# A change to a kernel

A Trainium2 kernel in raw Bass. Each change is traced through the code before it is run; then its result is given, and at the end why.

## The inputs

From the reference program:

~~~python
kernel_name = 'mk_gnn_preln_d1_gnn_r8_a7d820'
~~~

The reference program's inputs, by name, type and shape:

~~~text
x: float32 [18750, 64]
src: int32 [318750]
dst: int32 [318750]
edge_weight1: float32 [318750, 1]
L0_gnn_nbW0: float32 [64, 64]
L0_gnn_nbb0: float32 [64]
L0_gnn_selfW0: float32 [64, 64]
L0_gnn_selfb0: float32 [64]
L0_gnn_attW0: float32 [128, 1]
L0_gnn_attb0: float32 [1]
L0_gnn_nbW1: float32 [64, 64]
L0_gnn_nbb1: float32 [64]
L0_gnn_selfW1: float32 [64, 64]
L0_gnn_selfb1: float32 [64]
L0_gnn_attW1: float32 [128, 1]
L0_gnn_attb1: float32 [1]
~~~

## The kernel

This version passes the check below. Parts that the changes do not touch are left out, as marked.

~~~python
import concourse.bass as bass
from concourse import mybir
from contextlib import ExitStack
N, D, E = 18750, 64, 318750
P = 128
HI = -(-N // P)
NP = P * HI
CH = 8
SE = CH * P
RJ = 3
RP = -(-E // (SE * RJ))
NS = RP * RJ
NC = NS * CH
RW = RJ * SE
EP = NS * SE
PAD_ROW = NP
TABLE_ROWS = NP + P
GAMMA, ZETA = -0.45, 1.05
EPS_NOISE, EPS_DEG, EPS_LN = 1e-7, 1e-6, 1e-5
PIECES = 7
PH = HI // PIECES
PW = PH * D
# ... lines 23 to 29 stand in the diff
    row_d = nc.dram_tensor("row_d", (EP,), u16).ap()
# ... lines 31 to 37 stand in the diff
    tab_d = [[nc.dram_tensor(f"tab_d{L}_{k}", (TABLE_ROWS, D), f32).ap() for k in range(CH)] for L in range(2)]
    ctx = ExitStack()
    with ctx:
        def sb(name, shape, dt):
            return ctx.enter_context(nc.sbuf_tensor(name, shape, dt))
        def sem(name):
            return ctx.enter_context(nc.semaphore(name))
        cur = sb("cur", [P, HI * D], f32)
        work = sb("work", [P, HI * D], f32)
        rowf = sb("rowf", [P, NC], f32)
# ... lines 48 to 50 left out
        coli = sb("coli", [P, NC], i32)
        logit = sb("logit", [P, NC], f32)
        ga = sb("ga", [P, NC], f32)
        gb = sb("gb", [P, NC], f32)
        ones_lo = sb("ones_lo", [P, 2, SE], bf16)
        lo_bc = sb("lo_bc", [P, 2, SE], u16)
        row_bc = sb("row_bc", [P, 2, SE], u16)
# ... lines 58 to 64 stand in the diff
        trash = sb("trash", [P, 1], f32)
        ident = sb("ident", [P, P], f32)
        earlier = sb("earlier", [P, P], f32)
        W = [sb(f"W{L}", [D, 2 * D], f32) for L in range(2)]
        bias = [sb(f"bias{L}", [P, 1], f32) for L in range(2)]
        att = [sb(f"att{L}", [P, 2], f32) for L in range(2)]
        attb = [sb(f"attb{L}", [P, 1], f32) for L in range(2)]
        ab = sb("ab", [P, HI, 2], f32)
        abs3 = sb("abs3", [P, 3, 2, HI], bf16)
        abr = sb("abr", [P, 2, HI], f32)
# ... lines 75 to 98 stand in the diff
        B = [cur[0:RP, i * RW:(i + 1) * RW] for i in range(3)]
        U = [t[0:RP, 0:RW // 2].bitcast(u16) for t in (logit, ga, gb, rowf)]
        OB = [t[:, 0:2 * CH * HI].rearrange("p (h k n) -> p h k n", h=2, k=CH) for t in Y]
        OAw = [t[:, 2400:2400 + 2 * SE].rearrange("p (h k n) -> p h k n", h=2, k=CH) for t in Y]
        OA = [t[:, 4480:4480 + SE].bitcast(bf16).rearrange("p (h k n) -> p h k n", h=2, k=CH) for t in Y]
        s_pad, s_const, s_w, s_x = sem("s_pad"), sem("s_const"), sem("s_w"), sem("s_x")
        s_row, s_col, s_nz = sem("s_row"), sem("s_col"), sem("s_nz")
        s_u16, s_scr = sem("s_u16"), sem("s_scr")
# ... lines 107 to 113 stand in the diff
        s_oh = [sem("s_oh_r"), sem("s_oh_c")]
        s_g = [sem("s_g_r"), sem("s_g_c")]
        s_sel = [sem("s_sel_r"), sem("s_sel_c")]
        s_ob = sem("s_ob")
        s_oab, s_acm, s_R = sem("s_oab"), sem("s_acm"), sem("s_R")
        s_y, s_yd = sem("s_y"), sem("s_yd")
        s_oaw = sem("s_oaw")
        s_span, s_wide, s_local, s_basd, s_bases, s_bt, s_btd = (sem(n) for n in ("s_span", "s_wide", "s_local", "s_basd", "s_bases", "s_bt", "s_btd"))
        s_rl, s_cb, s_bw, s_cb2, s_yw = ([sem(f"{n}{h}") for h in range(2)] for n in ("s_rl", "s_cb", "s_bw", "s_cb2", "s_yw"))
        s_oc, s_ge, s_gev = sem("s_oc"), sem("s_ge"), sem("s_gev")
        s_zero = [sem("s_zero0"), sem("s_zero1")]
        s_rb = [sem("s_rb0"), sem("s_rb1")]
# ... lines 126 to 133 stand in the diff
        def steps(eng, n, body):
            body(0)
            with eng.Fori(1, n - 1) as i:
                body(i)
            body(n - 1)
        def rows_dma(eng, dram, tile, width, total, semaphore):
            full = total // width
            cut = full // 16 * 16
            for a, b in ((0, cut), (cut, full)):
# ... lines 143 to 151 stand in the diff
        def _(sp):
            sp.wait_ge(s_pad, 1)
            rows_dma(sp, src, A[0].bitcast(i32), RW, E, s_row)
            sp.wait_ge(s_pad, 2)
            rows_dma(sp, dst, A[1].bitcast(i32), RW, E, s_col)
            sp.wait_ge(s_pad, 3)
            rows_dma(sp, noise.rearrange("e o -> (e o)"), A[2], RW, E, s_nz)
            for L, (nbW, nbb, selfW, selfb, attW, attbias) in enumerate(params):
                sp.dma_start(W[L][:, 0:D], nbW).then_inc(s_w, 16)
                sp.dma_start(W[L][:, D:2 * D], selfW).then_inc(s_w, 16)
                sp.dma_start(bias[L][0:D, :], nbb.rearrange("(d o) -> d o", o=1)).then_inc(s_w, 16)
# ... lines 163 to 177 left out
            sp.dma_start(acc_d, cur[:, :]).then_inc(s_accd, 16)
# ... lines 179 to 181 left out
            is_local = sp.value_load(local[0:1, 0:1], min_val=0, max_val=1)
            def window(t):
                return sp.value_load(bases[0:1, bass.ds(t, 1)], min_val=0, max_val=NP - P)
            def spread(d, t):
                return d[bass.ds(t * SE, SE)].rearrange("(o f) -> o f", o=1).to_broadcast([P, SE])
# ... lines 187 to 193 stand in the diff
                        wait(sp, s_oh[t], base + i)
                        sp.dma_start(lo_bc[:, t, :], d[bass.ds(i * SE, SE)].rearrange("(o f) -> o f", o=1).to_broadcast([P, SE])).then_inc(s_lo[t], 16)
                def load_lo_local(i):
                    for h in range(2):
                        t = i * 2 + h
                        wait(sp, s_oh[0], base + t - 1)
                        sp.dma_start(lo_bc[:, h, :], spread(rlo_d, t)).then_inc(s_rl[h], 16)
# ... lines 201 to 207 stand in the diff
                    steps(sp, NS, load_lo)
                sp.wait_ge(s_y, L + 1)
                sp.dma_start(y_d[L].rearrange("(p f) d -> p (f d)", p=P), Y[L][:, :]).then_inc(s_yd, 16)
                def load_row(i):
                    for h in range(2):
                        wait(sp, s_sw, base + i * 2 + h - 1)
                        sp.dma_start(row_bc[:, h, :], row_d[bass.ds((i * 2 + h) * SE, SE)].rearrange("(o f) -> o f", o=1).to_broadcast([P, SE])).then_inc(s_rb[h], 16)
                def load_row_local(i):
                    for h in range(2):
                        t = i * 2 + h
                        wait(sp, s_sw, base + t - 1)
                        sp.dma_start(row_bc[:, h, :], spread(row_d, t)).then_inc(s_rb[h], 16)
                        wait(sp, s_oc, base + t - 1)
                        sp.dma_start(lo_bc[:, h, :], spread(crel_d, t)).then_inc(s_cb2[h], 16)
                        wait(sp, s_ge, base + t - 1)
                        sp.dma_start(yw[:, h, :], y_d[L][bass.ds(window(t), P), :]).then_inc(s_yw[h], 16)
                sp.wait_ge(s_yd, 16 * (L + 1))
                with sp.If(is_local):
                    steps(sp, NS // 2, load_row_local)
                with sp.Else():
                    steps(sp, NS // 2, load_row)
# ... lines 229 to 258 stand in the diff
            pool.iota(pid[:, :], [[0, 1]], base=0, channel_multiplier=1, allow_small_or_imprecise_dtypes=True).then_inc(s_const, 1)
            pool.iota(trash[:, :], [[0, 1]], base=NP, channel_multiplier=1, allow_small_or_imprecise_dtypes=True).then_inc(s_const, 1)
            pool.memset(ident[:, :], 0.0).then_inc(s_const, 1)
            pool.memset(earlier[:, :], 1.0).then_inc(s_const, 1)
            pool.memset(zero[:, :], 0.0).then_inc(s_const, 1)
# ... lines 264 to 270 left out
            pool.wait_ge(s_span, 2)
            pool.partition_all_reduce(wide[:, 1:2], wide[:, 0:1], P, bass.bass_isa.ReduceOp.max).then_inc(s_wide, 1)
            pool.wait_ge(s_local, 1)
            is_local = pool.value_load(local[0:1, 0:1], min_val=0, max_val=1)
            for L in range(2):
# ... lines 276 to 297 stand in the diff
                        for k in range(CH):
# ... lines 299 to 309 stand in the diff
        def _(act):
            def clear_tables(L):
                for k in range(CH):
                    t = tab_d[L][k].rearrange("(p r) d -> p (r d)", p=P)
# ... lines 314 to 354 stand in the diff
                def weigh(i):
                    for h in range(2):
                        t = i * 2 + h
                        act.wait_ge(s_oab, base + t + 1)
                        wait(act, s_acm, base + t - 1)
                        for k in range(CH):
                            act.activation(OAw[L][:, h, k, :], OA[L][:, h, k, :], ACT.Copy,
                                           scale=ga[:, bass.ds(t * CH + k, 1)]).then_inc(s_oaw, 1)
# ... lines 363 to 389 stand in the diff
            def link(ins):
                chained[0] += 1
                ins.then_inc(s_dve, 1)
                dve.wait_ge(s_dve, chained[0])
            dve.memset(A[0].bitcast(i32), PAD_ROW).then_inc(s_pad, 1)
            dve.memset(A[1].bitcast(i32), N - 1).then_inc(s_pad, 1)
            dve.memset(A[2], 0.5).then_inc(s_pad, 1)
            dve.memset(att[0][:, :], 0.0)
            dve.memset(att[1][:, :], 0.0).then_inc(s_pad, 1)
# ... lines 399 to 428 left out
            for a, d in enumerate(dest):
                dv = d[:, :].rearrange("q (p j k) -> q j k p", j=RJ, k=CH)
# ... lines 431 to 441 left out
            dve.tensor_scalar(ga[:, :], gb[:, :], EPS_NOISE, 1.0 - EPS_NOISE, ALU.max, ALU.min).then_inc(s_v2a, 1)
# ... lines 443 to 447 left out
            is_local = dve.value_load(local[0:1, 0:1], min_val=0, max_val=1)
            link(dve.memset(cur[96:P, :], 0.0))
            dve.sem_inc(s_split, 3)
            dve.wait_ge(s_x, 48)
            dve.wait_ge(s_const, 10)
# ... lines 453 to 459 stand in the diff
                link(dve.tensor_tensor(piece(work), piece(cur), s1.unsqueeze(2).to_broadcast([P, PH, D]), ALU.subtract))
                link(dve.tensor_tensor(sq, piece(work), piece(work), ALU.mult))
                dve.tensor_reduce(s0, sq, AX.X, ALU.add).then_inc(s_v2a, 1)
# ... lines 463 to 496 stand in the diff
                    dve.tensor_scalar(ones_lo[:, t, :], lo_bc[:, t, :], pid[:, 0:1], None, ALU.is_equal).then_inc(s_oh[t], 1)
                def select(t, i):
                    dve.wait_ge(s_g[t], base + i + 1)
                    wait(dve, s_sel[t], base + i)
                    for k in range(CH):
                        c = i * CH + k
                        ins = dve.scalar_tensor_tensor(
# ... lines 504 to 506 left out
                    ins.then_inc(s_sel[t], 1)
# ... lines 508 to 513 left out
                def row_one_hot(i, h):
                    dve.wait_ge(s_rl[h], (base // 2 + i + 1) * 16)
                    wait(dve, s_g[0], base + i * 2 + h - 1)
                    dve.tensor_scalar(ones_lo[:, h, :], lo_bc[:, h, :], pid[:, 0:1], None, ALU.is_equal).then_inc(s_oh[0], 1)
                def gather_local(i, last=False):
                    for h in range(2):
                        t = i * 2 + h
                        if not (last and h == 1):
# ... lines 522 to 528 stand in the diff
                            c = t * CH + k
                            ins = dve.scalar_tensor_tensor(
                                junk[0][:, k, :], iota[:, :], hif[:, bass.ds(c, 1)],
# ... lines 532 to 537 stand in the diff
                    with dve.Fori(1, NS // 2 - 1) as i:
                        gather_local(i)
                    gather_local(NS // 2 - 1, True)
                with dve.Else():
                    one_hot(0, 0)
                    with dve.Fori(0, NS - 1) as i:
                        gather(i)
                    gather(NS - 1, True)
                dve.wait_ge(s_sel[0], base + NS)
                dve.wait_ge(s_sel[1], base + NS)
# ... lines 548 to 555 left out
                def scatter(i):
                    for h in range(2):
                        t = i * 2 + h
                        wait(dve, s_acm, base + t - 1)
                        dve.tensor_tensor(OA[L][:, h, :, :], iota[:, 0:P].unsqueeze(1).to_broadcast([P, CH, P]),
                                          lof[:, bass.ds(t * CH, CH)].unsqueeze(2).to_broadcast([P, CH, P]), ALU.is_equal).then_inc(s_oab, 1)
                        dve.tensor_tensor(OB[L][:, h, :, :], iota[:, :].unsqueeze(1).to_broadcast([P, CH, HI]),
                                          hif[:, bass.ds(t * CH, CH)].unsqueeze(2).to_broadcast([P, CH, HI]), ALU.is_equal).then_inc(s_ob, 1)
                steps(dve, NS // 2, scatter)
                dve.wait_ge(s_R, L + 1)
                dve.tensor_scalar(abr[:, 0, :], psR[:, 0, 0:HI], EPS_DEG, None, ALU.add).then_inc(s_v2a, 1)
                dve.wait_ge(s_a2v, 4 + PIECES + 2 * L)
                link(dve.reciprocal(abr[:, 1, :], dinv[:, :]))
                link(dve.tensor_scalar(dinv[:, :], abr[:, 1, :], 0.0, 10.0, ALU.max, ALU.min))
# ... lines 570 to 593 stand in the diff
                        for k in range(CH):
                            ins = dve.tensor_scalar(Sw[:, h, k, :], row_bc[:, h, k * P:(k + 1) * P], rowf[:, bass.ds(c + k, 1)],
# ... lines 596 to 631 stand in the diff
            n = 0
            pe.wait_ge(s_split, 1)
            for a in (B[0], A[0], B[1], A[1], A[2]):
                for j in range(RJ):
                    for kk in range(2):
                        if n >= 6:
                            pe.wait_ge(s_tpe, n - 5)
                        for k in range(4):
                            f = (j * CH + kk * 4 + k) * P
                            ins = pe.transpose(psG[:, n % 6, k * RP:(k + 1) * RP], a[:, f:f + P], ident[0:RP, 0:RP])
                        ins.then_inc(s_tp, 1)
                        n += 1
            pe.wait_ge(s_w, 16 * 14)
            pe.wait_ge(s_local, 1)
# ... lines 646 to 673 stand in the diff
                        pe.wait_ge(s_oh[t], base + i + 1)
                        wait(pe, s_sel[t], base + i)
                        for k in range(CH):
                            for m in range(3):
                                ins = pe.matmul(psG[:, 3 * t + k // 3, (k % 3) * HI:(k % 3 + 1) * HI],
                                                ones_lo[:, t, k * P:(k + 1) * P], abs3[:, m, t, :], start=m == 0, stop=m == 2)
                        ins.then_inc(s_g[t], 1)
                def gather_local(i):
                    for h in range(2):
                        t = i * 2 + h
                        pe.wait_ge(s_oh[0], base + t + 1)
                        wait(pe, s_sel[0], base + t - 1)
                        for k in range(CH):
                            for m in range(3):
                                ins = pe.matmul(psG[:, 3 * h + k // 3, (k % 3) * HI:(k % 3 + 1) * HI],
                                                ones_lo[:, h, k * P:(k + 1) * P], abs3[:, m, 0, :], start=m == 0, stop=m == 2)
                        ins.then_inc(s_g[0], 1)
                        pe.wait_ge(s_oh[1], base + t + 1)
# ... lines 692 to 698 stand in the diff
                with pe.Else():
                    steps(pe, NS, gather)
                pe.wait_ge(s_sel[1], base + NS)
                pe.matmul(psR[:, 0, 0:HI], zero[:, 0:P], zero[:, 0:HI], start=True, stop=False)
                def scatter(i):
                    for h in range(2):
                        t = i * 2 + h
                        pe.wait_ge(s_ob, base + t + 1)
                        for k in range(CH):
                            pe.wait_ge(s_oaw, (base + t) * CH + k + 1)
                            ins = pe.matmul(psR[:, 0, 0:HI], OAw[L][:, h, k, :], OB[L][:, h, k, :], start=False, stop=False)
# ... lines 710 to 712 left out
                def body(i, by_window):
                    for h in range(2):
                        t = i * 2 + h
                        if by_window:
                            pe.wait_ge(s_oc, base + t + 1)
                            pe.wait_ge(s_yw[h], (base // 2 + i + 1) * 16)
                            wait(pe, s_gev, base + t - 1)
                            for k in range(CH):
                                ins = pe.matmul(psG[:, 2 + h, k * D:(k + 1) * D], OC[:, h, k * P:(k + 1) * P], yw[:, h, :], start=True, stop=True)
                            ins.then_inc(s_ge, 1)
                            pe.wait_ge(s_gev, base + t + 1)
                        else:
                            pe.wait_ge(s_gat[h], (base // 2 + i + 1) * 16 * CH)
                        pe.wait_ge(s_sw, base + t + 1)
                        wait(pe, s_mo, base + t - 1)
                        for k in range(CH):
                            ins = pe.matmul(psG[:, h, k * D:(k + 1) * D], Sw[:, h, k, :], G[:, h, k, :], start=True, stop=True)
                        ins.then_inc(s_pm, 1)
# ... lines 731 to 751 left out
~~~

## The check

Each version is built for the chip and then run in the instruction-level simulator with its race detector on. The run must end, and the outputs must be finite and agree with the reference within bounds. A version can fail by a data race, a semaphore race, a deadlock, NaN or inf, wrong values, a read of memory that it has not written, or a refusal by the build. The simulator fills memory that was never written with NaN and refuses most reads of bytes that still belong to an earlier tile.

## Change 1, to the kernel above

~~~diff
--- before.py
+++ after.py
@@ -23,7 +23,8 @@
 ZW = TABLE_ROWS * D // P // 8
 GH = 3
 NG = HI // GH
-assert HI % PIECES == 0 and HI % GH == 0 and NG % 2 == 1 and NS % 2 == 0
+GP = PH // GH
+assert HI % PIECES == 0 and PH % GH == 0 and GP % 2 == 1 and NS % 4 == 0
 def build(nc, x, src, dst, noise, params, out):
     f32, bf16, i32, u16 = mybir.dt.float32, mybir.dt.bfloat16, mybir.dt.int32, mybir.dt.uint16
     ALU, ACT, AX = mybir.AluOpType, mybir.ActivationFunctionType, mybir.AxisListType
@@ -31,7 +32,7 @@
     rlo_d = nc.dram_tensor("rlo_d", (EP,), u16).ap()
     crel_d = nc.dram_tensor("crel_d", (EP,), u16).ap()
     base_d = nc.dram_tensor("base_d", (NS,), i32).ap()
-    b_d = [nc.dram_tensor(f"b_d{L}", (NP, 1), f32).ap() for L in range(2)]
+    b_d = [nc.dram_tensor(f"b_d{L}", (NP, 3), bf16).ap() for L in range(2)]
     clo_d = nc.dram_tensor("clo_d", (EP,), u16).ap()
     acc_d = nc.dram_tensor("acc_d", (P, HI * D), f32).ap()
     y_d = [nc.dram_tensor(f"y_d{L}", (NP, D), f32).ap() for L in range(2)]
@@ -58,7 +59,7 @@
         Z = sb("Z", [P, CH * (P + HI)], f32)
         G = sb("G", [P, 2, CH, D], f32)
         Sw = sb("Sw", [P, 2, CH, P], f32)
-        Mo = sb("Mo", [P, 2, CH, D], f32)
+        Mo = work[:, 0:4 * CH * D].rearrange("p (u k d) -> p u k d", u=4, k=CH)
         zero = sb("zero", [P, ZW], f32)
         iota = sb("iota", [P, HI], f32)
         pid = sb("pid", [P, 1], f32)
@@ -75,24 +76,27 @@
         st = sb("st", [P, 2, PH], f32)
         eps = sb("eps", [P, 2], f32)
         dinv = sb("dinv", [P, HI], f32)
-        ridx = sb("ridx", [P, 2, CH], i32)
+        ridx = sb("ridx", [P, 4, CH], i32)
         cidx = sb("cidx", [P, 2, CH], i32)
         cnt = sb("cnt", [P, CH], f32)
         dtmp = sb("dtmp", [P, CH], f32)
         psG = ctx.enter_context(nc.psum_tensor("psG", [P, 6, 512], f32))
         psR = ctx.enter_context(nc.psum_tensor("psR", [P, 2, 512], f32))
-        bt = sb("bt", [P, HI], f32)
-        bw = sb("bw", [P, 2], f32)
+        bt = sb("bt", [P, HI, 3], bf16)
+        bw = sb("bw", [P, 2, 4], bf16)
         yw = sb("yw", [P, 2, D], f32)
         bases = sb("bases", [1, NS], i32)
         span = sb("span", [P, 3, RJ], f32)
         wide = sb("wide", [P, 2], f32)
         local = sb("local", [P, 1], i32)
+        OCb = Z[:, 0:SE].bitcast(bf16).rearrange("p (h n) -> p h n", h=2)
         OC = Z[:, 0:2 * SE].rearrange("p (h n) -> p h n", h=2)
         junk = [t.rearrange("p (k n) -> p k n", k=CH) for t in
                 (Sw[:, :, :, :].rearrange("p a k n -> p (a k n)")[:, 0:CH * HI], Z[:, 0:CH * HI])]
-        junk2 = sb("junk2", [P, CH, P], f32)
+        junk2 = work[:, 4 * CH * D:4 * CH * D + SE].rearrange("p (k n) -> p k n", k=CH)
         Xs = Z[:, 1536:1536 + 2 * GH * D].rearrange("p (s n) -> p s n", s=2)
+        hT = [Z[0:D, s * GH * P:(s + 1) * GH * P] for s in range(2)]
+        rT = [Z[:, (2 + s) * GH * P:(3 + s) * GH * P] for s in range(2)]
         X = [work, cur]
         Y = [cur, work]
         A = [work[0:RP, i * RW:(i + 1) * RW] for i in range(3)]
@@ -107,7 +111,7 @@
         s_split, s_tp, s_tpe = sem("s_split"), sem("s_tp"), sem("s_tpe")
         s_dve, s_v2a, s_a2v = sem("s_dve"), sem("s_v2a"), sem("s_a2v")
         s_acc, s_accd = sem("s_acc"), sem("s_accd")
-        s_stg = sem("s_stg")
+        s_stg, s_xp = sem("s_stg"), sem("s_xp")
         s_T, s_hT, s_mm, s_rT, s_sm, s_ab = (sem(n) for n in ("s_T", "s_hT", "s_mm", "s_rT", "s_sm", "s_ab"))
         s_abs, s_mask = sem("s_abs"), sem("s_mask")
         s_lo = [sem("s_lo_r"), sem("s_lo_c")]
@@ -126,8 +130,12 @@
         s_cnt, s_idx, s_sw, s_pm, s_mo = (sem(n) for n in ("s_cnt", "s_idx", "s_sw", "s_pm", "s_mo"))
         s_gat = [sem("s_gat0"), sem("s_gat1")]
         s_tab = [sem(f"s_tab{k}") for k in range(CH)]
-        s_tl = [sem("s_tl0"), sem("s_tl1")]
-        s_add, s_piece, s_outd = sem("s_add"), sem("s_piece"), [sem("s_outd0"), sem("s_outd1")]
+        s_tl = [sem(f"s_tl{k}") for k in range(4)]
+        s_accl, s_fin = sem("s_accl"), sem("s_fin")
+        s_add, s_piece, s_outd = sem("s_add"), sem("s_piece"), sem("s_outd")
+        slots = [tuple(range(u, min(u + 2, GP))) for u in range(0, GP, 2)]
+        def lag(u):
+            return 1 if u == 0 else 2
         def wait(eng, semaphore, value):
             if not isinstance(value, int) or value > 0:
                 eng.wait_ge(semaphore, value)
@@ -143,9 +151,6 @@
                 eng.dma_start(tile[a:b, 0:width], dram[a * width:b * width].rearrange("(p f) -> p f", f=width)).then_inc(semaphore, 16)
             rest = total - full * width
             eng.dma_start(tile[full:full + 1, 0:rest], dram[full * width:total].rearrange("(p f) -> p f", p=1)).then_inc(semaphore, 16)
-        def stored(i):
-            tail = (N - N // HI * HI) * D
-            return 16 * sum(2 + (j * PW < tail) for j in range(i % 2, i + 1, 2))
         xv = x.rearrange("n d -> (n d)")
         block = ctx.enter_context(nc.Block())
         @block.sync
@@ -187,7 +192,7 @@
             for L in range(2):
                 base = L * NS
                 sp.wait_ge(s_bt, L + 1)
-                sp.dma_start(b_d[L].rearrange("(p f) o -> p (f o)", p=P), bt[:, :]).then_inc(s_btd, 16)
+                sp.dma_start(b_d[L].rearrange("(p f) o -> p (f o)", p=P), bt[:, :, :].rearrange("p f o -> p (f o)")).then_inc(s_btd, 16)
                 sp.wait_ge(s_btd, 16 * (L + 1))
                 def load_lo(i):
                     for t, d in enumerate((rlo_d, clo_d)):
@@ -201,7 +206,7 @@
                         wait(sp, s_oh[1], base + t - 1)
                         sp.dma_start(row_bc[:, h, :], spread(crel_d, t)).then_inc(s_cb[h], 16)
                         wait(sp, s_g[1], base + t - 1)
-                        sp.dma_start(bw[:, h:h + 1], b_d[L][bass.ds(window(t), P), :]).then_inc(s_bw[h], 16)
+                        sp.dma_start(bw[:, h, 0:3], b_d[L][bass.ds(window(t), P), :]).then_inc(s_bw[h], 16)
                 with sp.If(is_local):
                     steps(sp, NS // 2, load_lo_local)
                 with sp.Else():
@@ -229,30 +234,15 @@
                 for k in range(CH):
                     sp.wait_ge(s_tab[k], 16 * NS * (L + 1))
                 sp.wait_ge(s_yd, 16 * (L + 1))
-                srcs = [tab_d[L][k][0:NP, :].rearrange("(p f) d -> p (f d)", p=P) for k in range(CH)] + [acc_d] * L
-                before = 0 if L == 0 else PIECES * CH
-                for i in range(PIECES):
-                    for k, s_ in enumerate(srcs):
-                        n = before + i * len(srcs) + k
-                        if n >= before + 2:
-                            sp.wait_ge(s_add, n - 1)
-                        sp.dma_start(work[:, (n % 2) * PW:(n % 2 + 1) * PW], s_[:, i * PW:(i + 1) * PW]).then_inc(s_tl[n % 2], 16)
+                def load_piece(i):
+                    for k in range(CH):
+                        wait(sp, s_add, (L * PIECES + i) * CH + k - 3)
+                        t = tab_d[L][k][0:NP, :].rearrange("(p f) d -> p (f d)", p=P)
+                        sp.dma_start(work[:, (k % 4) * PW:(k % 4 + 1) * PW], t[:, bass.ds(i * PW, PW)]).then_inc(s_tl[k % 4], 16)
                     if L == 1:
-                        sp.wait_ge(s_piece, i + 1)
-                        o = work[:, (2 + i % 2) * PW:(3 + i % 2) * PW]
-                        a, b = i * PW, (i + 1) * PW
-                        full = N // HI
-                        tail = (N - full * HI) * D
-                        ov = out.rearrange("n d -> (n d)")
-                        main = ov[0:full * HI * D].rearrange("(p f) -> p f", f=HI * D)
-                        cut = full // 16 * 16
-                        sp.dma_start(main[0:cut, a:b], o[0:cut, :]).then_inc(s_outd[i % 2], 16)
-                        sp.dma_start(main[cut:full, a:b], o[cut:full, :]).then_inc(s_outd[i % 2], 16)
-                        w = min(b, tail) - a
-                        if w > 0:
-                            sp.dma_start(ov[full * HI * D + a:full * HI * D + a + w].rearrange("(o f) -> o f", o=1), o[full:full + 1, 0:w]).then_inc(s_outd[i % 2], 16)
-            for i in (PIECES - 2, PIECES - 1):
-                sp.wait_ge(s_outd[i % 2], stored(i))
+                        wait(sp, s_piece, i)
+                        sp.dma_start(work[:, 5 * PW:6 * PW], acc_d[:, bass.ds(i * PW, PW)]).then_inc(s_accl, 16)
+                steps(sp, PIECES, load_piece)
         @block.gpsimd
         def _(pool):
             pool.iota(iota[:, :], [[1, HI]], base=0, channel_multiplier=0, allow_small_or_imprecise_dtypes=True).then_inc(s_const, 1)
@@ -276,22 +266,22 @@
                 base = L * NS
                 pool.wait_ge(s_yd, 16 * (L + 1))
                 pool.wait_ge(s_zero[L], 16 * CH * 8)
-                def add_messages(i, h):
-                    t = i * 2 + h
+                def add_messages(t, u):
                     pool.wait_ge(s_mo, base + t + 1)
                     for k in range(CH):
                         wait(pool, s_tab[k], (base + t) * 16)
                         pool.nop(nofuse=True)
                         pool.indirect_dma_start(
-                            out=tab_d[L][k], out_offset=bass.IndirectOffsetOnAxis(ap=ridx[:, h, k:k + 1], axis=0),
-                            in_=Mo[:, h, k, :], in_offset=None, compute_op=ALU.add).then_inc(s_tab[k], 16)
+                            out=tab_d[L][k], out_offset=bass.IndirectOffsetOnAxis(ap=ridx[:, u, k:k + 1], axis=0),
+                            in_=Mo[:, u, k, :], in_offset=None, compute_op=ALU.add).then_inc(s_tab[k], 16)
                 def body_local(i):
-                    for h in range(2):
-                        pool.wait_ge(s_idx, base + i * 2 + h + 1)
-                        add_messages(i, h)
+                    for u in range(4):
+                        pool.wait_ge(s_idx, base + i * 4 + u + 1)
+                        add_messages(i * 4 + u, u)
                 def body(i):
-                    for h in range(2):
-                        t = i * 2 + h
+                    for u in range(4):
+                        h = u % 2
+                        t = i * 4 + u
                         pool.wait_ge(s_idx, base + t + 1)
                         wait(pool, s_pm, base + t - 1)
                         pool.nop(nofuse=True)
@@ -299,11 +289,11 @@
                             pool.indirect_dma_start(
                                 out=G[:, h, k, :], out_offset=None, in_=y_d[L],
                                 in_offset=bass.IndirectOffsetOnAxis(ap=cidx[:, h, k:k + 1], axis=0)).then_inc(s_gat[h], 16)
-                        add_messages(i, h)
+                        add_messages(t, u)
                 with pool.If(is_local):
-                    steps(pool, NS // 2, body_local)
+                    steps(pool, NS // 4, body_local)
                 with pool.Else():
-                    steps(pool, NS // 2, body)
+                    steps(pool, NS // 4, body)
             for k in range(CH):
                 pool.wait_ge(s_tab[k], 16 * NS * 2)
         @block.scalar
@@ -314,41 +304,44 @@
                     for i in range(8):
                         act.dma_start(t[:, i * ZW:(i + 1) * ZW], zero[:, :]).then_inc(s_zero[L], 16)
             act.wait_ge(s_const, 8)
-            clear_tables(0)
             act.wait_ge(s_v2a, 1)
             act.activation(logit[:, :], ga[:, :], ACT.Ln).then_inc(s_a2v, 1)
             act.activation(gb[:, :], ga[:, :], ACT.Ln, bias=1.0, scale=-1.0).then_inc(s_a2v, 1)
-            for p_ in range(PIECES):
+            clear_tables(0)
+            def deviations(p_):
                 act.wait_ge(s_v2a, 2 + p_)
                 act.activation(st[:, 1, :], st[:, 0, :], ACT.Sqrt, bias=eps[:, 0:1], scale=1.0 / D).then_inc(s_a2v, 1)
+            deviations(0)
             act.wait_ge(s_w, 16 * 14)
             act.wait_ge(s_local, 1)
             is_local = act.value_load(local[0:1, 0:1], min_val=0, max_val=1)
             for L in range(2):
                 base = L * NS
-                def node_group(g, slot):
-                    n = L * NG + g
-                    hT = Z[0:D, slot * 384:(slot + 1) * 384]
-                    rT = Z[:, 768 + slot * 384:768 + (slot + 1) * 384]
-                    act.wait_ge(s_T, n + 1)
-                    act.activation(hT, psG[0:D, slot, 0:384], ACT.Copy).then_inc(s_hT, 1)
-                    act.wait_ge(s_mm, n + 1)
-                    wait(act, s_sm, n - 1)
-                    act.activation(rT, psG[:, 2 + slot, 0:384], ACT.Relu, bias=bias[L][:, 0:1]).then_inc(s_rT, 1)
-                def pair(i):
-                    for s in range(2):
-                        node_group(i * 2 + s, s)
-                steps(act, NG // 2, pair)
-                node_group(NG - 1, 0)
-                def col_values(i):
-                    for h in range(2):
-                        t = i * 2 + h
-                        act.wait_ge(s_g[1], base + t + 1)
-                        act.activation(gb[:, bass.ds(t * CH, CH)], psR[:, h, 0:CH], ACT.Copy).then_inc(s_sel[1], 1)
-                with act.If(is_local):
-                    steps(act, NS // 2, col_values)
-                with act.Else():
-                    act.nop()
+                def node_piece(p_):
+                    if L == 0 and (not isinstance(p_, int) or p_ + 1 < PIECES):
+                        deviations(p_ + 1)
+                    act.wait_ge(s_xp, L * PIECES + p_ + 1)
+                    for us in slots:
+                        for u in us:
+                            g = p_ * GP + u
+                            wait(act, s_T, L * NG + g + 1 - lag(u))
+                            act.activation(Xs[:, u % 2, :], X[L][:, bass.ds(g * (GH * D), GH * D)], ACT.Copy).then_inc(s_stg, 1)
+                        for u in us:
+                            act.wait_ge(s_T, L * NG + p_ * GP + u + 1)
+                            act.activation(hT[u % 2], psG[0:D, u % 2, 0:GH * P], ACT.Copy).then_inc(s_hT, 1)
+                        for u in us:
+                            n = L * NG + p_ * GP + u
+                            act.wait_ge(s_mm, n + 1)
+                            wait(act, s_sm, n + 1 - lag(u))
+                            act.activation(rT[u % 2], psG[:, 2 + u % 2, 0:GH * P], ACT.Relu, bias=bias[L][:, 0:1]).then_inc(s_rT, 1)
+                        for u in us:
+                            g = p_ * GP + u
+                            act.wait_ge(s_sm, L * NG + g + 1)
+                            act.activation(ab[:, bass.ds(g * GH, GH), :].rearrange("p h t -> p (h t)"),
+                                           psG[:, 4 + u % 2, 0:2 * GH], ACT.Copy).then_inc(s_ab, 1)
+                steps(act, PIECES, node_piece)
+                if L == 0:
+                    clear_tables(1)
                 act.wait_ge(s_v2a, 2 + PIECES + 2 * L)
                 act.activation(gb[:, :], ga[:, :], ACT.Sigmoid).then_inc(s_a2v, 1)
                 act.wait_ge(s_mask, L + 1)
@@ -363,27 +356,37 @@
                 steps(act, NS // 2, weigh)
                 act.wait_ge(s_v2a, 3 + PIECES + 2 * L)
                 act.activation(dinv[:, :], abr[:, 0, :], ACT.Sqrt).then_inc(s_a2v, 1)
-                if L == 0:
-                    clear_tables(1)
-                def messages(i, h):
-                    t = i * 2 + h
+                def messages(t, u):
                     act.wait_ge(s_pm, base + t + 1)
                     for k in range(CH):
-                        wait(act, s_tab[k], (base + t - 1) * 16)
-                    act.activation(Mo[:, h, :, :].rearrange("p k d -> p (k d)"), psG[:, h, :], ACT.Copy).then_inc(s_mo, 1)
+                        wait(act, s_tab[k], (base + t - 3) * 16)
+                    act.activation(Mo[:, u, :, :].rearrange("p k d -> p (k d)"), psG[:, u % 2, :], ACT.Copy).then_inc(s_mo, 1)
                 def body(i):
-                    for h in range(2):
-                        messages(i, h)
+                    for u in range(4):
+                        messages(i * 4 + u, u)
                 def body_local(i):
-                    for h in range(2):
-                        act.wait_ge(s_ge, base + i * 2 + h + 1)
-                        wait(act, s_pm, base + i * 2 + h - 1)
+                    for u in range(4):
+                        t, h = i * 4 + u, u % 2
+                        act.wait_ge(s_ge, base + t + 1)
+                        wait(act, s_pm, base + t - 1)
                         act.activation(G[:, h, :, :].rearrange("p k d -> p (k d)"), psG[:, 2 + h, :], ACT.Copy).then_inc(s_gev, 1)
-                        messages(i, h)
+                        messages(t, u)
                 with act.If(is_local):
-                    steps(act, NS // 2, body_local)
+                    steps(act, NS // 4, body_local)
                 with act.Else():
-                    steps(act, NS // 2, body)
+                    steps(act, NS // 4, body)
+            full = N // HI
+            cut = full // 16 * 16
+            flat = out.rearrange("n d -> (n d)")
+            main = flat[0:full * HI * D].rearrange("(p f) -> p f", f=HI * D)
+            def store_piece(i):
+                act.wait_ge(s_piece, i + 1)
+                for a, b in ((0, cut), (cut, full)):
+                    act.dma_start(main[a:b, bass.ds(i * PW, PW)], cur[a:b, bass.ds(i * PW, PW)]).then_inc(s_outd, 16)
+            steps(act, PIECES, store_piece)
+            tail = (N - full * HI) * D
+            act.dma_start(flat[full * HI * D:N * D].rearrange("(p f) -> p f", p=1), cur[full:full + 1, 0:tail]).then_inc(s_outd, 16)
+            act.wait_ge(s_outd, 16 * (2 * PIECES + 1))
         @block.vector
         def _(dve):
             chained = [0]
@@ -453,7 +456,7 @@
             for p_ in range(PIECES):
                 def piece(t):
                     return t[:, p_ * PW:(p_ + 1) * PW].rearrange("p (h d) -> p h d", d=D)
-                sq = Z[:, 0:PW].rearrange("p (h d) -> p h d", d=D)
+                sq = Sw[:, :, :, :].rearrange("p a k n -> p (a k n)")[:, 0:PW].rearrange("p (h d) -> p h d", d=D)
                 s0, s1 = st[:, 0, :], st[:, 1, :]
                 link(dve.tensor_reduce(s0, piece(cur), AX.X, ALU.add))
                 link(dve.tensor_scalar(s1, s0, 1.0 / D, None, ALU.mult))
@@ -463,34 +466,21 @@
                 dve.wait_ge(s_a2v, 3 + p_)
                 link(dve.reciprocal(s0, s1))
                 link(dve.tensor_tensor(piece(work), piece(work), s0.unsqueeze(2).to_broadcast([P, PH, D]), ALU.mult))
-                link(dve.tensor_scalar(piece(work), piece(work), 0.0, None, ALU.max))
+                dve.tensor_scalar(piece(work), piece(work), 0.0, None, ALU.max).then_inc(s_xp, 1)
+                dve.wait_ge(s_xp, p_ + 1)
                 link(dve.tensor_tensor(piece(cur), piece(cur), piece(work), ALU.add))
             dve.sem_inc(s_acc, 1)
             for L in range(2):
                 base = L * NS
-                def stage(g, slot):
-                    wait(dve, s_T, L * NG + g - 1)
-                    dve.tensor_copy(Xs[:, slot, :], X[L][:, bass.ds(g * (GH * D), GH * D)]).then_inc(s_stg, 1)
-                def node_group(g, slot):
-                    n = L * NG + g
-                    dve.wait_ge(s_sm, n + 1)
-                    dve.tensor_copy(ab[:, bass.ds(g * GH, GH), :], psG[:, 4 + slot, 0:2 * GH].rearrange("p (h t) -> p h t", t=2)).then_inc(s_ab, 1)
-                def pair(i):
-                    for s in range(2):
-                        stage(i * 2 + s, s)
-                    for s in range(2):
-                        node_group(i * 2 + s, s)
-                steps(dve, NG // 2, pair)
-                stage(NG - 1, 0)
-                node_group(NG - 1, 0)
                 dve.wait_ge(s_ab, NG * (L + 1))
-                dve.tensor_copy(bt[:, :], ab[:, :, 1]).then_inc(s_bt, 1)
                 abv = ab[:, :, :].rearrange("p h t -> p t h")
                 link(dve.tensor_copy(abs3[:, 0, :, :], abv))
                 link(dve.tensor_tensor(abr[:, :, :], abv, abs3[:, 0, :, :], ALU.subtract))
                 link(dve.tensor_copy(abs3[:, 1, :, :], abr[:, :, :]))
                 link(dve.tensor_tensor(abr[:, :, :], abr[:, :, :], abs3[:, 1, :, :], ALU.subtract))
                 dve.tensor_copy(abs3[:, 2, :, :], abr[:, :, :]).then_inc(s_abs, 1)
+                dve.wait_ge(s_abs, L + 1)
+                dve.tensor_copy(bt[:, :, :], abs3[:, :, 1, :].rearrange("p m h -> p h m")).then_inc(s_bt, 1)
                 def one_hot(t, i):
                     dve.wait_ge(s_lo[t], (base + i + 1) * 16)
                     wait(dve, s_g[t], base + i)
@@ -522,7 +512,7 @@
                             row_one_hot(i + h, 1 - h)
                         dve.wait_ge(s_cb[h], (base // 2 + i + 1) * 16)
                         wait(dve, s_g[1], base + t - 1)
-                        dve.tensor_scalar(OC[:, h, :], row_bc[:, h, :], pid[:, 0:1], None, ALU.is_equal).then_inc(s_oh[1], 1)
+                        dve.tensor_scalar(OCb[:, h, :], row_bc[:, h, :], pid[:, 0:1], None, ALU.is_equal).then_inc(s_oh[1], 1)
                         dve.wait_ge(s_g[0], base + t + 1)
                         wait(dve, s_sel[0], base + t)
                         for k in range(CH):
@@ -532,6 +522,9 @@
                                 psG[:, 3 * h + k // 3, (k % 3) * HI:(k % 3 + 1) * HI], ALU.is_equal, ALU.mult,
                                 accum_out=ga[:, bass.ds(c, 1)])
                         ins.then_inc(s_sel[0], 1)
+                        dve.wait_ge(s_g[1], base + t + 1)
+                        dve.tensor_reduce(gb[:, bass.ds(t * CH, CH)], psR[:, h, 0:3 * CH].rearrange("p (k m) -> p k m", m=3),
+                                          AX.X, ALU.add).then_inc(s_sel[1], 1)
                 with dve.If(is_local):
                     row_one_hot(0, 0)
                     gather_local(0)
@@ -570,24 +563,25 @@
                 dve.tensor_tensor(Y[L][:, :].rearrange("p (h d) -> p h d", d=D), X[L][:, :].rearrange("p (h d) -> p h d", d=D),
                                   dinv[:, :].unsqueeze(2).to_broadcast([P, HI, D]), ALU.mult).then_inc(s_y, 1)
                 def body(i, by_window):
-                    for h in range(2):
-                        t = i * 2 + h
+                    for u in range(4):
+                        t, h = i * 4 + u, u % 2
                         c = t * CH
                         wait(dve, s_idx, base + t)
-                        dve.wait_ge(s_rb[h], ((base // 2) + i + 1) * 16)
+                        dve.wait_ge(s_rb[h], (base // 2 + i * 2 + u // 2 + 1) * 16)
                         for k in range(CH):
                             dve.scalar_tensor_tensor(junk2[:, k, :], row_bc[:, h, k * P:(k + 1) * P], rowf[:, bass.ds(c + k, 1)],
                                                      earlier[:, :], ALU.is_equal, ALU.mult, accum_out=cnt[:, k:k + 1])
                         for k in range(CH):
-                            wait(dve, s_tab[k], (base + t - 1) * 16)
+                            wait(dve, s_tab[k], (base + t - 3) * 16)
+                        wait(dve, s_pm, base + t - 1)
                         dve.tensor_copy(cidx[:, h, :], coli[:, bass.ds(c, CH)])
                         dve.tensor_scalar(dtmp[:, :], rowf[:, bass.ds(c, CH)], -1.0, trash[:, 0:1], ALU.mult, ALU.add).then_inc(s_cnt, 1)
                         dve.wait_ge(s_cnt, (base + t) * 2 + 1)
                         dve.scalar_tensor_tensor(dtmp[:, :], cnt[:, :], 1.0, dtmp[:, :], ALU.min, ALU.mult).then_inc(s_cnt, 1)
                         dve.wait_ge(s_cnt, (base + t) * 2 + 2)
-                        dve.tensor_tensor(ridx[:, h, :], dtmp[:, :], rowf[:, bass.ds(c, CH)], ALU.add).then_inc(s_idx, 1)
+                        dve.tensor_tensor(ridx[:, u, :], dtmp[:, :], rowf[:, bass.ds(c, CH)], ALU.add).then_inc(s_idx, 1)
                         if by_window:
-                            dve.wait_ge(s_cb2[h], (base // 2 + i + 1) * 16)
+                            dve.wait_ge(s_cb2[h], (base // 2 + i * 2 + u // 2 + 1) * 16)
                             wait(dve, s_ge, base + t - 1)
                             dve.tensor_scalar(OC[:, h, :], lo_bc[:, h, :], pid[:, 0:1], None, ALU.is_equal).then_inc(s_oc, 1)
                         wait(dve, s_pm, base + t - 1)
@@ -596,36 +590,37 @@
                                                     ga[:, bass.ds(c + k, 1)], ALU.is_equal, ALU.mult)
                         ins.then_inc(s_sw, 1)
                 with dve.If(is_local):
-                    steps(dve, NS // 2, lambda i: body(i, True))
+                    steps(dve, NS // 4, lambda i: body(i, True))
                 with dve.Else():
-                    steps(dve, NS // 2, lambda i: body(i, False))
-                parts = CH + L
-                before = 0 if L == 0 else PIECES * CH
-                for p_ in range(PIECES):
-                    S = work[:, (2 + p_ % 2) * PW:(3 + p_ % 2) * PW]
-                    if L == 1 and p_ >= 2:
-                        dve.wait_ge(s_outd[p_ % 2], stored(p_ - 2))
-                    for k in range(parts):
-                        n = before + p_ * parts + k
-                        dve.wait_ge(s_tl[n % 2], 16 * (n // 2 + 1))
-                        T = work[:, (n % 2) * PW:(n % 2 + 1) * PW]
+                    steps(dve, NS // 4, lambda i: body(i, False))
+                def combine(i):
+                    S = work[:, 4 * PW:5 * PW]
+                    C = cur[:, bass.ds(i * PW, PW)]
+                    dv = dinv[:, bass.ds(i * PH, PH)].unsqueeze(2).to_broadcast([P, PH, D])
+                    def by_node(t):
+                        return t.rearrange("p (h d) -> p h d", d=D)
+                    for k in range(CH):
+                        n = (L * PIECES + i) * CH + k
+                        dve.wait_ge(s_tl[k % 4], 16 * ((L * PIECES + i) * 2 + k // 4 + 1))
+                        T = work[:, (k % 4) * PW:(k % 4 + 1) * PW]
                         if k == 0:
-                            ins = dve.tensor_copy(S, T)
+                            if L == 0:
+                                dve.wait_ge(s_xp, PIECES + i)
+                            dve.tensor_copy(S, T).then_inc(s_add, 1)
                         else:
-                            ins = dve.tensor_tensor(S, S, T, ALU.add)
-                        ins.then_inc(s_add, 1)
+                            dve.tensor_tensor(S, S, T, ALU.add).then_inc(s_add, 1)
                         dve.wait_ge(s_add, n + 1)
-                        if k == CH - 1:
-                            Sv = S.rearrange("p (h d) -> p h d", d=D)
-                            dv = dinv[:, p_ * PH:(p_ + 1) * PH].unsqueeze(2).to_broadcast([P, PH, D])
-                            C = cur[:, p_ * PW:(p_ + 1) * PW]
-                            if L == 0:
-                                link(dve.tensor_tensor(C.rearrange("p (h d) -> p h d", d=D), Sv, dv, ALU.mult))
-                            else:
-                                link(dve.tensor_tensor(Sv, Sv, dv, ALU.mult))
-                                link(dve.tensor_tensor(S, S, C, ALU.add))
-                    if L == 1:
-                        dve.sem_inc(s_piece, 1)
+                    if L == 0:
+                        dve.tensor_tensor(by_node(C), by_node(S), dv, ALU.mult).then_inc(s_xp, 1)
+                    else:
+                        dve.tensor_tensor(by_node(S), by_node(S), dv, ALU.mult).then_inc(s_fin, 1)
+                        dve.wait_ge(s_accl, 16 * (i + 1))
+                        dve.wait_ge(s_fin, i * 2 + 1)
+                        dve.tensor_tensor(S, S, C, ALU.add).then_inc(s_fin, 1)
+                        dve.wait_ge(s_fin, i * 2 + 2)
+                        dve.tensor_tensor(C, S, work[:, 5 * PW:6 * PW], ALU.add).then_inc(s_piece, 1)
+                        dve.wait_ge(s_piece, i + 1)
+                steps(dve, PIECES, combine)
         @block.tensor
         def _(pe):
             pe.wait_ge(s_const, 10)
@@ -646,28 +641,28 @@
             is_local = pe.value_load(local[0:1, 0:1], min_val=0, max_val=1)
             for L in range(2):
                 base = L * NS
-                def pair(i, slots=2):
-                    for s in range(slots):
-                        g = i * 2 + s
-                        pe.wait_ge(s_stg, L * NG + g + 1)
-                        for b in range(GH):
-                            ins = pe.transpose(psG[0:D, s, b * P:(b + 1) * P], Xs[:, s, b * D:(b + 1) * D], ident[:, :])
-                        ins.then_inc(s_T, 1)
-                    for s in range(slots):
-                        n = L * NG + i * 2 + s
-                        pe.wait_ge(s_hT, n + 1)
-                        wait(pe, s_rT, n - 1)
-                        pe.matmul(psG[:, 2 + s, 0:384], W[L][:, :], Z[0:D, s * 384:(s + 1) * 384], start=True, stop=True).then_inc(s_mm, 1)
-                    for s in range(slots):
-                        n = L * NG + i * 2 + s
-                        pe.wait_ge(s_rT, n + 1)
-                        wait(pe, s_ab, n - 1)
-                        rT = Z[:, 768 + s * 384:768 + (s + 1) * 384]
-                        for b in range(GH):
-                            ins = pe.matmul(psG[:, 4 + s, 2 * b:2 * b + 2], rT[:, b * P:(b + 1) * P], att[L][:, :], start=True, stop=True)
-                        ins.then_inc(s_sm, 1)
-                steps(pe, NG // 2, pair)
-                pair(NG // 2, 1)
+                def node_piece(p_):
+                    for us in slots:
+                        for u in us:
+                            pe.wait_ge(s_stg, L * NG + p_ * GP + u + 1)
+                            pe.nop(nofuse=True)
+                            for b in range(GH):
+                                ins = pe.transpose(psG[0:D, u % 2, b * P:(b + 1) * P], Xs[:, u % 2, b * D:(b + 1) * D], ident[:, :])
+                            ins.then_inc(s_T, 1)
+                        for u in us:
+                            n = L * NG + p_ * GP + u
+                            pe.wait_ge(s_hT, n + 1)
+                            wait(pe, s_rT, n + 1 - lag(u))
+                            pe.matmul(psG[:, 2 + u % 2, 0:GH * P], W[L][:, :], hT[u % 2], start=True, stop=True).then_inc(s_mm, 1)
+                        for u in us:
+                            n = L * NG + p_ * GP + u
+                            pe.wait_ge(s_rT, n + 1)
+                            wait(pe, s_ab, n + 1 - lag(u))
+                            for b in range(GH):
+                                ins = pe.matmul(psG[:, 4 + u % 2, 2 * b:2 * b + 2], rT[u % 2][:, b * P:(b + 1) * P], att[L][:, :], start=True, stop=True)
+                            ins.then_inc(s_sm, 1)
+                pe.wait_ge(s_tpe, 5 * RJ * 2)
+                steps(pe, PIECES, node_piece)
                 pe.wait_ge(s_abs, L + 1)
                 def gather(i):
                     for t in range(2):
@@ -692,7 +687,7 @@
                         pe.wait_ge(s_bw[h], (base // 2 + i + 1) * 16)
                         wait(pe, s_sel[1], base + t - 1)
                         for k in range(CH):
-                            ins = pe.matmul(psR[:, h, k:k + 1], OC[:, h, k * P:(k + 1) * P], bw[:, h:h + 1], start=True, stop=True)
+                            ins = pe.matmul(psR[:, h, 3 * k:3 * k + 3], OCb[:, h, k * P:(k + 1) * P], bw[:, h, 0:3], start=True, stop=True)
                         ins.then_inc(s_g[1], 1)
                 with pe.If(is_local):
                     steps(pe, NS // 2, gather_local)
~~~

### Trace

1. Hunks in order.
 - Constants: GP = PH // GH, and the assert changes.
 - b_d becomes (NP, 3) bf16.
 - Mo and junk2 become views of work, and Mo gets four slots.
 - ridx gets 4 slots; bt and bw become bf16 triples; OCb, hT and rT are views of Z.
 - Semaphores: s_xp, four s_tl, s_accl, s_fin, a single s_outd; slots and lag are new, stored goes.
 - sp: b_d store, bw load, load_piece. Pool: groups of four.
 - act: deviations, node_piece, clear_tables(1) moved, messages over four slots, store_piece.
 - dve: sq moves to Sw, s_xp, bt copy, OCb, reduce into gb, four-slot body, combine.
 - pe: node_piece, s_tpe wait, bf16 column matmul.

2. Sizes. HI = 147, NP = 18816, RP = 104, NS = 312, NC = 2496, PH = 21, PW = 1344, NG = 49, GP = 7. The assert holds: 21 % 3 = 0, 7 is odd, 312 % 4 = 0. slots is (0,1), (2,3), (4,5), (6,). One piece is 7*192 = 1344 floats, which equals PW. SBUF shrinks, since two 4 KiB tiles leave.

3. Statistics. act runs deviations(0), then node_piece(p_) first calls deviations(p_+1). steps gives p_ = 0, 1..5, 6; the last is an int and 7 < 7 is false, so seven calls run. Could this deadlock? dve piece 1 needs s_a2v >= 4, which comes from deviations(1) in node_piece(0), before any wait on s_xp. dve piece 0 needs only deviations(0). The W loads are issued by sp ahead of acc_d, so s_w does not depend on s_acc. No cycle.

4. sq in Sw and Xs in Z: act may now write Z while dve is in later pieces. dve's square uses Sw[0:1344] of 2048, so the two do not meet. act reads a piece of work only after `act.wait_ge(s_xp, L * PIECES + p_ + 1)`, and dve afterwards only reads that piece for cur += work.

5. Node slots, Xs. u=0 follows u=6, both in slot 0, so lag is 1: s_T >= n means groups through n-1 are done. u=1 reuses the slot of n-3 and waits s_T >= n-1; u=2..6 reuse n-2 and wait s_T >= n-1. At L=0, p_=0 the values are 0 and 0, skipped. Middle trip p_=3, u=0: n=21, s_T >= 21, met by group 20.

6. Node PSUM. A transpose into bank u%2 must follow act's read of the same bank; pe has itself waited s_hT for that older group before its matmul. Banks 2 and 3 wait s_rT >= n+1-lag, banks 4 and 5 wait s_ab likewise; rT's buffer waits s_sm; hT is rewritten after act has waited s_mm. For pair (0,1): T0 T1, mm0 mm1, sm0 sm1 against stage, hT, rT, ab in the same order. mm1 needs s_rT only through the group before u=0. No cycle. The preparatory transposes in banks 0-5 come in 5*3*2 = 30 groups; `pe.wait_ge(s_tpe, 5 * RJ * 2)` orders them. The increments of s_tpe are in left-out lines; n - 5 shows one per n.

7. L=1 node work overlaps L=0's combine. Is Z or psG still in use? act enters after its last messages, having waited s_ge for OC and s_pm for the product; its own copy out of banks 0..3 precedes the staging that pe waits for. combine touches work, cur and dinv only, and publishes cur per piece by s_xp = 8 + i, which act awaits as 7 + p_ + 1. That matches.

8. Column values. bt is copied from abs3 after `dve.wait_ge(s_abs, L + 1)`, so all three parts are written. bt is 441 bf16 per partition, equal to b_d's rows of 147*3. bw[:, h, 0:3] receives [128, 3]. OCb is Z[:,0:1024] as 2048 bf16, two halves of 1024. Both matmul operands are bf16; the output is psR[:, h, 3k:3k+3], fp32, and each product by a one-hot is exact. The start flags clear bits and not data, as the Trainium skill's PSUM page states, and nothing accumulates across those columns.

9. Order there: dve reduces after s_g[1] >= base+t+1, pe rewrites bank h only after s_sel[1] >= base+t-1, so the other bank is used meanwhile. s_sel[1] had come from act; it now comes from dve on the local path, once per t. Does the new wait block? pe at t needs s_oh[1], already issued by dve, and s_bw, which sp loads after s_g[1] >= t-1. It proceeds. gb is later read by dve after s_sel[1], 312 counts.

10. Mo and junk2 in work: at L=1 work is Y, being stored to y_d. Could dve write junk2 during that DMA? Its first write follows s_rb[h] >= 157*16, and sp issues that load after `sp.wait_ge(s_yd, 16 * (L + 1))`. Mo follows s_pm, which follows gathers or yw, also after s_yd. At L=0, X = work has been read by the product that increments s_y. Mo is 0..2047, junk2 2048..3071, disjoint.

11. Four slots. Slot u at t was used at t-4. act and dve wait s_tab[k] >= (base+t-3)*16, which counts scatters 0..t-4. First trips give -3..0 and skip; t=4 needs 16. cidx keeps two slots, and the added `wait(dve, s_pm, base + t - 1)` shows gather t-2 consumed. s_rb uses t//2 = i*2 + u//2. pe and sp stay in pairs with the same counts.

12. combine. Load n into slot k%4 waits s_add >= n-3, so n-4 was consumed; n=4 waits 1, and piece 1's n=8 waits 5. s_tl gets two loads per piece per slot, awaited as 16*(2*(7L+i) + k//4 + 1). S is rewritten after s_xp >= 7+i at L=0, or s_piece at L=1. sp's first load waits all s_tab, so Mo reads are over; the junk2 writes precede the s_idx increments behind those scatters. acc_d goes to 6720..8063, reused after s_piece >= i. s_fin 2i+1 and 2i+2 separate the in-place steps. The sum is conv + cur + acc as before.

13. Output. full = 127, cut = 112, tail = 81*64 = 5184. Two stores per piece plus one are 15; the final wait is 240. Each follows s_piece >= i+1, and cur is not rewritten later. The tail row follows s_piece >= 7. clear_tables(1) still precedes pool's s_zero[1] wait.

14. Weighing. No fault was found. The riskiest access is junk2 and Mo inside work while Y[1] is being stored, closed by `sp.wait_ge(s_yd, 16 * (L + 1))` ahead of load_row. What remains is register offsets in act's SBUF-side stores and the unseen s_tpe increments. The forecast is a pass.

Verdict before the run: it passes the check (chance of passing: 83 in 100).

### Result

The version passed the check.

## Why change 1 passed

A near version deadlocked:

~~~text
DeadlockException: Deadlock detected!
simulate(): machine quiescent with 6 timeline(s) still parked — deadlock:
  The program has branches, so an instruction said to be still to come may never run.
  Core 0: DVE is stuck at I-9994 (TensorCopy, kernel.py:608): s_xp (Sem118) is 14 and must be >= 15. Everything found on this core that adds to it has run; DVE I-7897 (TensorTensor, kernel.py:613) is the last in program order.
  Core 0: ACT is stuck at I-12652 (FusedRegOps, just before kernel.py:385): s_piece (Sem188) is 1 and must be >= 2. DVE I-10066 (TensorTensor, kernel.py:620) would add 1, but comes 30 instructions after I-9994, where DVE is stuck; 1 more instruction would add to it.
[cut]
~~~

From that version to this one:

~~~diff
--- before.py
+++ after.py
@@ -605,5 +605,6 @@
                         T = work[:, (k % 4) * PW:(k % 4 + 1) * PW]
                         if k == 0:
-                            wait(dve, s_xp, L * PIECES + i + PIECES)
+                            if L == 0:
+                                dve.wait_ge(s_xp, PIECES + i)
                             dve.tensor_copy(S, T).then_inc(s_add, 1)
                         else:
~~~

The delicate place is the rewrite of the single sum buffer `S` in `combine`. Its guard differs by layer, because the last read of `S` increments a different semaphore in each.

`s_xp` gains 7 from the statistics pieces and 7 from the `L == 0` branch `dve.tensor_tensor(by_node(C), by_node(S), dv, ALU.mult).then_inc(s_xp, 1)`, so its total is 14. At L=0, trip i waits for 7+i, which shows that trip i-1 has finished reading `S`. At L=1 the last step increments `s_piece`, and `dve.wait_ge(s_piece, i + 1)` ends every trip, so the next copy into `S` is ordered without `s_xp`.

The near version ran `wait(dve, s_xp, L * PIECES + i + PIECES)` in both layers. At L=1, i=0 that asks for 14 and passes; at i=1 it asks for 15, which nothing can supply. The message says just this: DVE at a TensorCopy with `s_xp` 14 and 15 needed, every increment already run, and ACT waiting for `s_piece` 2 while it stands at 1, which fits `act.wait_ge(s_piece, i + 1)` in `store_piece`. The line `if L == 0:` prevents it. The rule, that a wait must not exceed the increments that exist, comes from the code's counts and the message. No run on a chip is shown.

The trace in hindsight. The forecast was right. Step 12 decided it, with "S is rewritten after s_xp >= 7+i at L=0, or s_piece at L=1"; step 7 supplies the L=0 increments, 8+i after trip i. The trace did not total `s_xp` at 14, and step 14 ranked another access as riskiest.



Step 6 rested on left-out lines for the increments of `s_tpe`, as it said. The pass settles in the simulator that the wait for 30 is met, and that the register-offset stores from act, left open in step 14, are accepted by the build and run.

To carry over. When a two-layer loop body guards a buffer with a semaphore that only one layer's branch increments, total its increments over the whole program and check the wait on the other layer's first and second trips, since the first may still pass.
